# A change to a kernel

A Trainium2 kernel in raw Bass. Each change is traced through the code before it is run; then its result is given, and at the end why.

## The inputs

From the reference program:

~~~python
kernel_name = 'mk_gnn_ffn_d1_gnn_r8_9b7e7c'
~~~

The reference program's inputs, by name, type and shape:

~~~text
x: float32 [1250, 768]
src: int32 [21250]
dst: int32 [21250]
L0_gnn_W1: float32 [1024, 768]
L0_gnn_att_src1: float32 [8, 128]
L0_gnn_att_dst1: float32 [8, 128]
L0_gnn_b1: float32 [1024]
L0_gnn_W2: float32 [768, 1024]
L0_gnn_att_src2: float32 [1, 768]
L0_gnn_att_dst2: float32 [1, 768]
L0_gnn_b2: float32 [768]
L0_ffn_fc1_w: float32 [384, 768]
L0_ffn_fc1_b: float32 [384]
L0_ffn_fc2_w: float32 [768, 384]
L0_ffn_fc2_b: float32 [768]
L0_ffn_gate_pair: float32 [6, 2, 768]
L0_ffn_atom_in_w: float32 [5, 384, 768]
L0_ffn_atom_in_b: float32 [5, 384]
L0_ffn_atom_out_w: float32 [5, 768, 384]
L0_ffn_atom_out_b: float32 [5, 768]
L0_ffn_balance_bias: float32 [6, 2]
~~~

## The kernel

This version passes the check below. Parts that the changes do not touch are left out, as marked.

~~~python
from contextlib import ExitStack
import concourse.bass as bass
from concourse import mybir
F32 = mybir.dt.float32
F32R = mybir.dt.float32r
F16 = mybir.dt.float16
I32 = mybir.dt.int32
ACT = mybir.ActivationFunctionType
ALU = mybir.AluOpType
RMAX = bass.bass_isa.ReduceOp.max
N, D = 1250, 768
H, C = 8, 128
HC = H * C
FH = 384
NE = 21250
NP = 125
NT = N // NP
NG = NT // 2
GW = 2 * NP
# ... lines 20 to 30 left out
KD, KC, KF = D // 128, HC // 128, FH // 128
HALF = D // 2
NCLS, NATOM = 6, 5
TOK = 32
QW = D // 4
UNIT0, PIECE = 256, 128
UNITS = [range(0, 8), range(8, NATOM * KF)]
# ... lines 38 to 41 left out
FLOOR = -1e29
LATE = 6
# ... lines 44 to 49 left out
THIRDS = ((6, 0, 352), (7, 352, 704), (5, 704, WH))
# ... lines 51 to 84 left out
def down_bank(i, j):
    return 2 if (i, j) == (NG - 1, 1) else 6
def gnn_ffn_kernel(nc, x, src_cols, dst_cols, dst_rows, W1, W1T, as1T, ad1T, b1c, W2, W2T, as2T, ad2T,
# ... lines 88 to 94 left out
    with ctx:
        def sb(name, shape, dt=F32, where=ctx):
            return where.enter_context(nc.sbuf_tensor(name, shape, dt))
        def sem(name):
            return ctx.enter_context(nc.semaphore(name))
# ... lines 100 to 109 left out
        fc1b_sb = sb("fc1b_sb", [128, KF])
# ... lines 111 to 119 left out
        w_ctx.close()
        w_ctx = ExitStack()
        atom_w = [sb(f"atom_w{i}", [128, KD * FH], F32, w_ctx) for i in range(2)]
        tok_ctx = ExitStack()
        gp = sb("gp", [NCLS, 2, D], F32, tok_ctx)
        tok_ctx.close()
        tok_ctx = ExitStack()
        bo = sb("bo", [NCLS, 2, D], F32, tok_ctx)
        tok_ctx.close()
        tok_ctx = ExitStack()
        cw = sb("cw", [NCLS, 2, D], F32, tok_ctx)
        tok_ctx.close()
        w_ctx.close()
        w_ctx = ExitStack()
        w2_sb = sb("w2_sb", [128, KC, D + 2], F32, w_ctx)
        w_ctx.close()
        w2_lo = sb("w2_lo", [128, KC, D + 2], F32R)
        two_ctx = ExitStack()
        h2_hi = sb("h2_hi", [NP, NT, D], F32R, two_ctx)
        x5 = sb("x5", [NP, D], F32, two_ctx)
        lo_ctx = ExitStack()
        h1Tt_lo = [sb(f"h1Tt_lo{p}", [C, H, NP], F32R, lo_ctx) for p in range(2)]
# ... lines 142 to 149 stand in the diff
        wrow1 = sb("wrow1", [2 * H, D], F32, early)
        srci = sb("srci", [CE, NCH], I32, early)
# ... lines 152 to 196 left out
        whole = ExitStack()
# ... lines 198 to 202 left out
        whole = ExitStack()
# ... lines 204 to 212 left out
        p3 = ExitStack()
        asb = [sb("asb0", [128, 2, N], F32, p3), None]
        L = [sb(f"L{r}", [NP, N], F32, p3) for r in range(4)]
        asb[1] = sb("asb1", [128, 2, N], F32, p3)
# ... lines 217 to 228 left out
        PT = [sb(f"PT{s}", [NP, NT, GW], F32, p3) for s in range(2)]
        hT = sb("hT", [C, H, N], F32, p3)
        p3.close()
        p4 = ExitStack()
        w2_ctx = ExitStack()
        w2_hi = sb("w2_hi", [128, KC, D + 2], F32R, w2_ctx)
# ... lines 235 to 254 stand in the diff
        den5 = sb("den5", [NP, 2], F32, p4)
        dn5 = sb("dn5", [NP, 2], F32, p4)
        rden5 = sb("rden5", [NP, 2], F32, p4)
        stats5 = [sb(f"stats5_{j}", [NP, 2, 6], F32, p4) for j in range(2)]
        mv5 = [sb(f"mv5_{j}", [NP, 2], F32, p4) for j in range(2)]
# ... lines 260 to 267 stand in the diff
        nr = sb("nr", [NCLS, 3], F32, p4)
        sr = sb("sr", [NCLS, 3], F32, p4)
# ... lines 270 to 282 stand in the diff
        att1_in, att_in, w1n_in, w2n_in, w2_in = (sem(n) for n in ("att1_in", "att_in", "w1n_in", "w2n_in", "w2_in"))
        w1_in = [sem(f"w1_in{i}") for i in range(KD // 2)]
        ffn_in, bias_in, edges_in = sem("ffn_in"), sem("bias_in"), sem("edges_in")
# ... lines 286 to 310 left out
        nadh_done, stt_done, max_done, nm_ready = (sem(n) for n in ("nadh_done", "stt_done", "max_done", "nm_ready"))
        exp_done, tb_full, tb_evac, agg_done = (sem(n) for n in ("exp_done", "tb_full", "tb_evac", "agg_done"))
        dn_done, rden_ready, rden_turned, rden_rows = (
            sem(n) for n in ("dn_done", "rden_ready", "rden_turned", "rden_rows"))
        agg_out, rden_stored, scaled, relu_done = (sem(n) for n in ("agg_out", "rden_stored", "scaled", "relu_done"))
        rd_first, rd_in = sem("rd_first"), [sem(f"rd_in{p}") for p in range(2)]
# ... lines 317 to 330 stand in the diff
        atom_used, cls_in, hid_done = sem("atom_used"), sem("cls_in"), sem("hid_done")
        tokT_done, tok_saved, cand_read = sem("tokT_done"), sem("tok_saved"), sem("cand_read")
        pre_done, units_turned = sem("pre_done"), sem("units_turned")
# ... lines 334 to 340 stand in the diff
        @block.sync
        def _(sp):
# ... lines 343 to 345 left out
            def store_lc(t):
                sp.wait_ge(lc_done, t + 1)
                flat = lc_d.rearrange("n m -> (n m)")[t * NP * N:(t + 1) * NP * N]
# ... lines 349 to 372 left out
            sp.dma_start(fc1b_sb[:, :], fc1b).then_inc(bias_in, 16)
# ... lines 374 to 414 left out
            def store_reciprocals(m, h, rows, t0, t1):
                sp.wait_ge(rden_rows, m + 1)
                sp.dma_start(rden_d[ds(h, 1), t0 * NP:t1 * NP].rearrange("a (t n) -> (a t) n", t=t1 - t0),
                             rows.rearrange("t a n -> t (a n)")).then_inc(rden_stored, 16)
# ... lines 419 to 424 left out
            with sp.Fori(0, H // 2 - 1) as hh:
                for q in range(2):
# ... lines 427 to 431 left out
                    sp.wait_ge(agg_done, NG * (2 * hh + q) + NG)
                    load_features(q, 2 * hh + q + 2)
            sp.wait_ge(wattp, 3)
            sp.dma_start(w2_sb[:, :, 0:D], W2T.rearrange("(k p) n -> p k n", p=128)).then_inc(w2_in, 16)
            def load_reciprocals(t):
                if t >= 4:
                    sp.wait_ge(scaled, t - 1)
                to = (rdA if t < 2 else rdT)[t % 2]
# ... lines 440 to 454 left out
            def lc_load(n):
                if n > 0:
                    sp.wait_ge(max5, n)
                for a, b in ROWS:
                    sp.dma_start(LCt[a:b, :], lc_d[n * NP + a:n * NP + b, :]).then_inc(lct_in, 16)
            def out_store(i, j):
# ... lines 461 to 463 left out
                for a, b in ((first, first + CUT), (first + CUT, NP)):
                    sp.dma_start(out[t * NP + a:t * NP + b, :], x2f[j][a:b, :]).then_inc(out_stored[j], 16)
# ... lines 466 to 479 left out
            sp.dma_start(b2_sb[:, :], b2.to_broadcast([128, D])).then_inc(bias_in, 16)
            sp.dma_start(fc2b_sb[:, :], fc2b.to_broadcast([128, D])).then_inc(bias_in, 16)
            sp.dma_start(gp[:, :, :], gate_pair).then_inc(cls_in, 16)
            sp.dma_start(bal[:, :], balance).then_inc(cls_in, 16)
            sp.dma_start(fc1_sb[:, :, :], fc1T.rearrange("(k p) n -> p k n", p=128)).then_inc(ffn_in, 16)
# ... lines 485 to 487 left out
            sp.dma_start(fc2_sb[:, :, :], fc2T.rearrange("(k p) n -> p k n", p=128)).then_inc(ffn_in, 16)
            lc_load(4)
            sp.wait_ge(gate_step, 5)
            for r, rows in enumerate(([r for _, r in ATOM_SRC], [l for l, _ in ATOM_SRC])):
                for n in range(0, NCLS):
                    sp.dma_start(bo[n:n + 1, r, :], atom_outb[rows[n]:rows[n] + 1, :]).then_inc(bo_in, 16)
# ... lines 494 to 513 left out
            sp.dma_start(out[0:NCLS, :], tok_x[:, :]).then_inc(cls_stored, 16)
            sp.wait_ge(out_done[0], NG)
            for a, b in ROWS:
                sp.dma_start(out[N - GW + a:N - GW + b, :], x2f[0][a:b, :]).then_inc(out_stored[0], 16)
            sp.wait_ge(out_done[1], NG)
            for a, b in ROWS:
                sp.dma_start(out[N - NP + a:N - NP + b, 0:HALF], x2f[1][a:b, 0:HALF]).then_inc(out_stored[1], 16)
            sp.wait_ge(out_done[1], NG + 1)
            sp.dma_start(out[N - NP:N - NP + CUT, HALF:D], x2f[1][0:CUT, HALF:D]).then_inc(out_stored[1], 16)
# ... lines 523 to 526 left out
        def _(pool):
# ... lines 528 to 546 left out
            def scale_by_sums(t):
                p = t % 2
                pool.wait_ge(sq_ready, t)
                pool.tensor_scalar(var[p][:, :], mv[p][:, 1:2], 1.0 / D, LN_EPS, ALU.mult, ALU.add).then_inc(rstd_ready, 1)
# ... lines 551 to 567 left out
            pool.dma_start(row_d[:, :, ROWN:N], rows1[:, :, ROWN:N]).then_inc(rows_stored, 16)
# ... lines 569 to 574 left out
            def start_out(n):
# ... lines 576 to 578 left out
                pool.tensor_tensor(x2f[j][:, :], x2[j][:, :], fc2b_sb[0:NP, :], ALU.add).then_inc(x2f_done[j], 1)
# ... lines 580 to 591 left out
            pool.wait_ge(agg_done, NG * H)
# ... lines 593 to 600 left out
            pool.tensor_tensor(sr[:, :], sq[:, :], powers[0:NCLS, 1:4], ALU.pow).then_inc(gate_root, 1)
# ... lines 602 to 605 left out
        def _(act):
# ... lines 607 to 615 left out
            def normalise(t):
# ... lines 617 to 619 left out
                act.activation(xn[p][:, :], xin[p][:, :], ACT.Identity, bias=nmr[p][:, 0:1],
                               scale=rstd[:, t:t + 1]).then_inc(xn_ready, 1)
# ... lines 622 to 636 left out
            def log_counts(t):
                act.wait_ge(cnt_full, t + 1)
                freed(act, lc_stored[t % 2], TWO * (t // 2))
                for b in range(3):
                    c0, c1 = b * 2 * GW, min((b + 1) * 2 * GW, SUB * GW)
                    last = act.activation(LCw[t % 2][:, c0:c1], bank[b][0:NP, 0:c1 - c0], ACT.Ln,
                                          bias=tiny[:, 0:1], scale=2.0)
                last.then_inc(ln_done, 1)
            def features_out(t):
# ... lines 646 to 648 left out
                scale = 1.0
                if t in CENTRED:
                    act.wait_ge(rstd_ready, 2 * t + 1)
                    scale = rstd[:, t:t + 1]
# ... lines 653 to 665 left out
            def centre_first():
                act.wait_ge(stat_step, 3)
                act.activation(xn[0][:, :], xin[0][:, :], ACT.Identity, bias=nmr[0][:, 0:1], scale=1.0).then_inc(xn_ready, 1)
            def means(t):
# ... lines 670 to 673 left out
                act.activation(xn[p][:, :], xin[p][:, :], ACT.Identity, bias=0.0, scale=1.0,
                               accum_out=mv[p][:, 0:1]).then_inc(mean_step, 1)
                act.wait_ge(mean_step, 2 * t - 1)
                act.activation(stats[p][:, 0, 0:1], mv[p][:, 0:1], ACT.Copy, scale=-1.0 / D).then_inc(mean_step, 1)
                act.wait_ge(mean_step, 2 * t)
            def centre(t):
# ... lines 680 to 684 left out
                act.activation(xin[p][:, :], xn[p][:, :], ACT.Square, accum_out=mv[p][:, 1:2]).then_inc(sq_ready, 1)
            def squares(t):
                p = t % 2
                freed(act, rstd_ready, 2 * t - 4)
                act.activation(xn[p][:, :], xin[p][:, :], ACT.Square, bias=stats[p][:, 0, 0:1], scale=1.0,
                               accum_out=mv[p][:, 1:2]).then_inc(sq_ready, 1)
# ... lines 691 to 700 left out
            for k in range(KD):
                act.wait_ge(w1_in[k // 2], 16)
                act.copy(w1_hi[:, k, 0:HC], w1_sb[:, k, 0:HC]).then_inc(w1_hi_done, 1)
# ... lines 704 to 737 left out
            def exp(hh, k, first=False, last=False):
# ... lines 739 to 741 left out
                act.wait_ge(nm_ready, n + 1)
                for j in range(2):
                    r, t = (2 * k + j) % 4, 2 * g + j
                    e = act.activation(L[r][:, :], L[r][:, :], ACT.Exp, bias=nm[q][:, t:t + 1], scale=1.0,
                                       accum_out=den[q][:, t:t + 1])
                e.then_inc(exp_done, 1)
            def evac(hh, k, first=False, last=False):
# ... lines 749 to 752 left out
                for b in range(5):
                    act.wait_ge(tb_full, NG * n + b + 1)
                    if b == 0 and not (first and k - lag < 2):
                        act.wait_ge(agg_done, n + -1)
# ... lines 757 to 759 left out
            def rows_out_of(hh, k, first=False, last=False):
# ... lines 761 to 765 left out
                to = rlast[:, ds(hh if k else hh + -1, 1), 0:NP] if (t0, t1) == (LATE, NT) else None
                if to is None:
                    to = rrow[t0:t1, ds(h, 1), 0:NP]
                act.copy(to.rearrange("t a n -> t (a n)"), bank[4][0:t1 - t0, 0:NP]).then_inc(rden_rows, 1)
            def sums_out(hh, k, first=False, last=False):
# ... lines 771 to 778 left out
                act.wait_ge(agg_done, n + 1)
                act.copy(hT[:, ds(h, 1), g * GW:(g + 1) * GW].rearrange("c h n -> c (h n)"),
                         bank[2 + (k - lag) % 2][:, 0:GW]).then_inc(agg_out, 1)
# ... lines 782 to 796 left out
            act.wait_ge(watt_done, 6)
            act.wait_ge(tb_full, NG * NG * H)
# ... lines 799 to 805 stand in the diff
                    part = hT[:, h:h + 1, ds((2 * i + p) * NP, NP)].rearrange("c h n -> c (h n)")
                    r = act.activation(part, part, ACT.Relu, bias=b1_sb[:, h:h + 1], scale=1.0)
                r.then_inc(relu_done, 1)
            def tile_of_hT(p, i):
# ... lines 810 to 812 left out
                act.copy(h1Tt_hi[p][:, :, :], hT[:, :, ds((2 * i + p) * NP, NP)]).then_inc(tile_ready, 1)
            def h2_out(p, i):
                act.wait_ge(h2_full, 2 * i + (p + 1))
                for b in range(2):
                    c = act.copy(h2_hi[:, ds(2 * i + p, 1), b * HALF:(b + 1) * HALF].rearrange("p t n -> p (t n)"),
                                 bank[2 * p + b][0:NP, 0:HALF])
# ... lines 819 to 822 left out
            w2_higher(range(2, KC - 2))
            tile_of_hT(1, 0)
            w2_higher(range(KC - 2, KC))
# ... lines 826 to 830 left out
            act.wait_ge(agg_done, NG * H)
# ... lines 832 to 836 left out
            def slope_5(n):
# ... lines 838 to 841 left out
                    act.wait_ge(h2b_done, n + 1)
                act.activation(L5[j][:, :], as2[:, :], ACT.Identity, bias=nad2[:, n:n + 1], scale=SLOPE
# ... lines 844 to 857 stand in the diff
                for c in range(3):
                    act.wait_ge(y_full, 3 * i + c + 1)
                    act.copy(yT[:, 2 * c:2 * c + 2, :, :], bank[YBANK[c]][:, 0:2 * GW]
                             .rearrange("p (k j n) -> p k j n", k=2, j=2)).then_inc(y_evac, 1)
# ... lines 862 to 874 stand in the diff
                    last = act.copy(pre[0:rows, at0:at0 + PIECE], bank[7][0:rows, UNIT0 + at0:UNIT0 + at0 + PIECE])
                last.then_inc(pre_done, 1)
            def hidden_of_atoms(part):
                act.wait_ge(units_turned, part + 1)
                for c, u in enumerate(UNITS[part]):
                    at0 = TOK * (c % 4)
                    g = act.activation(hid[:, u, :], bank[c // 4][:, at0:at0 + NCLS], ACT.Gelu,
                                       bias=atom_b[:, u:u + 1], scale=1.0)
# ... lines 883 to 893 left out
            exp_5(2)
            exp_5(3)
# ... lines 896 to 901 stand in the diff
            hidden_of_atoms(0)
            exp_5(4)
# ... lines 904 to 924 left out
            act.dma_start(out[N - NP + CUT:N, HALF:D], x2f[1][CUT:NP, HALF:D]).then_inc(out_stored[1], 16)
        @block.tensor
        def _(pe):
# ... lines 928 to 1013 left out
            def products(t, parts=(0, 1, 2), pieces=None, count=None):
                whole = pieces in (None, THIRDS[2:])
# ... lines 1016 to 1110 left out
            def turn_bank(hh, k, b, first=False, last=False):
# ... lines 1112 to 1115 left out
                if b == 0:
                    pe.wait_ge(exp_done, n + 1)
# ... lines 1118 to 1134 left out
            def aggregate(hh, k, b, first=False, last=False):
# ... lines 1136 to 1152 left out
                if b == 4:
                    mm.then_inc(agg_done, 1)
# ... lines 1155 to 1170 left out
            for k in range(2 * NG):
# ... lines 1172 to 1180 left out
                if k == 8:
                    pe.wait_ge(tb_evac, NG * (k - 1))
                    for c in range(KC):
# ... lines 1184 to 1195 left out
            pe.wait_ge(tb_evac, NG * NG * H)
            def second_features(p, i):
# ... lines 1198 to 1204 stand in the diff
                    for k in range(KC):
                        if part < 2 and p == 0 and isinstance(i, int) and i == 0:
                            pe.wait_ge(split, k + 1)
                        for b, (c0, w) in enumerate(((0, HALF), (HALF, HALF + 2))):
                            mm = pe.matmul(bank[2 * p + b][0:NP, 0:w], rows[p][:, k, :], weights[:, k, c0:c0 + w],
                                           start=(part == 0 and k == 0), stop=(part == 2 and k == KC - 1))
# ... lines 1211 to 1229 left out
            for k in range(KC):
                mm = pe.matmul(bank[6][0:NP, 0:GW], watt2[:, k, 0:1].to_broadcast([128, NP]), hT[:, k, N - GW:N],
                               start=(k == 0), stop=(k == KC - 1))
            mm.then_inc(row_full, 1)
            spread_logits(1, NG - 2)
            second_features(0, NG - 1)
            second_features(1, NG - 1)
# ... lines 1237 to 1243 stand in the diff
                    pe.wait_ge(t5_evac, 5 * i + (b - 2))
                elif b == 2:
# ... lines 1246 to 1253 left out
                for s in range(2):
                    for j in range(2):
                        mm = pe.transpose(bank[T5BANK[i][b]][0:NP, (2 * s + j) * NP:(2 * s + j + 1) * NP],
                                          L5[j][:, (2 * b + s) * NP:(2 * b + s + 1) * NP], ident[0:NP, 0:NP])
                mm.then_inc(t5_full, 1)
            def turn_units(part):
                pe.wait_ge(pre_done, part + 1)
                for c in range(0, len(UNITS[part]), 4):
                    rows, at0 = TOK * min(4, len(UNITS[part]) - c), c // 4 * PIECE
                    mm = pe.transpose(bank[c // 4][:, 0:rows], pre[0:rows, at0:at0 + PIECE],
                                      ident[0:rows, 0:rows])
                mm.then_inc(units_turned, 1)
            TERMS = {"hh": (PT5_hi, h2_hi), "hl": (PT5_hi, h2_lo), "lh": (PT5_lo, h2_hi)}
            def add_5(i, j, b, term, sources):
                rows, features = TERMS[term]
# ... lines 1269 to 1295 left out
            def half_5(i, j, b):
                if j == 1 and b == 0:
                    freed(pe, x2_done[1], i)
                for term in ("hh", "hl", "lh"):
                    mm = add_5(i, j, b, term, range(NT))
# ... lines 1301 to 1307 stand in the diff
                    if c == 2:
# ... lines 1309 to 1319 left out
            def atom_units(part):
                pe.wait_ge(tokT_done, 1)
                units = UNITS[part]
                for c in range(0, len(units), 4):
                    four = units[c:c + 4]
                    for a in sorted({u // KF for u in four}):
                        pe.wait_ge(atom_in_sem[a % 3], 16 * (a // 3 + 1))
                    for k in range(KD):
                        for q, u in enumerate(four):
# ... lines 1329 to 1331 left out
                            mm = pe.matmul(bank[7][TOK * q:TOK * (q + 1), at0:at0 + PIECE], tokT[:, k, :],
                                           w[:, k, m * PIECE:(m + 1) * PIECE], start=(k == 0), stop=(k == KD - 1))
                mm.then_inc(atom_used, (2, NATOM - 2)[part])
            def ffn_up(i, part=None):
# ... lines 1336 to 1339 left out
                for m in range(KF):
                    for k in range(KD):
                        mm = pe.matmul(bank[6 + m // 2][:, (m % 2) * GW:(m % 2 + 1) * GW],
# ... lines 1343 to 1345 left out
                    if m > 0:
                        mm.then_inc(hid_full, 1)
            def ffn_down(i, j):
                if j == 0:
                    pe.wait_ge(gelu_done, 2 * i + 1)
                    if i < 2:
                        pe.wait_ge(pre_done, i + 1)
                elif i == NG - 1:
# ... lines 1354 to 1365 stand in the diff
                pe.wait_ge(pick_done, 12)
                atoms = (range(3, 5), range(0, 3))[r]
                for a in atoms:
                    s = NATOM + a
                    pe.wait_ge(atom_in_sem[s % 3], 16 * (s // 3 + 1))
                    w = atom_w[s % 3][:, :].rearrange("p (m n) -> p m n", m=KF)
                    for m in range(KF):
                        for c in range(4):
                            mm = pe.matmul(bank[0][32 * c:32 * c + NCLS, 0:QW], pick[:, a, m, :],
                                           w[:, m, c * QW:(c + 1) * QW], start=(a == atoms[0] and m == 0),
                                           stop=(a == atoms[-1] and m == KF - 1))
# ... lines 1377 to 1380 left out
            for i in range(1, NG):
# ... lines 1382 to 1385 left out
                if i == 1:
                    pe.wait_ge(ffn_in, 32)
# ... lines 1388 to 1401 left out
        def _(dve):
            def first_statistics():
# ... lines 1404 to 1411 left out
                dve.tensor_scalar(nmr[0][:, :], mv[0][:, 0:1], -1.0, None, ALU.mult).then_inc(stat_step, 1)
# ... lines 1413 to 1442 left out
            dve.tensor_scalar(qa[:, :], srcf[:, :], 1.0 / GW, 0.5 / GW - 0.5, ALU.mult, ALU.add).then_inc(edge_step, 1)
# ... lines 1444 to 1513 left out
            def mend(t):
                dve.wait_ge(ln_done, t + 1)
                v = LCw[t % 2][:, :]
                dve.scalar_tensor_tensor(v, v, 1e30, v, ALU.mult, ALU.min).then_inc(lc_done, 1)
            def first_column_out():
# ... lines 1519 to 1521 left out
                dve.tensor_scalar(nad1[:, :, 0], bank[5][0:NP, LOGIT0 + H:LOGIT0 + 2 * H], rstd[:, 0:1], SLOPE - 1.0,
                                  ALU.mult, ALU.mult).then_inc(col_done, 1)
            def column_scaled(t):
                dve.wait_ge(h1_out, t + 1)
                dve.tensor_scalar(nad1[:, :, t], cols[t % 2][:, H:2 * H], SLOPE - 1.0, None, ALU.mult).then_inc(col_done, 1)
            def rows_of(t):
# ... lines 1528 to 1530 left out
                dve.tensor_scalar(rows1[:, 1, t * NP:(t + 1) * NP], turned, SLOPE, None, ALU.mult).then_inc(rows_out, 1)
# ... lines 1532 to 1568 left out
            def watt2_out():
# ... lines 1570 to 1572 left out
                dve.tensor_copy(w2_sb[:, :, D:D + 2], both).then_inc(watt_done, 1)
# ... lines 1574 to 1585 left out
            for k in range(KD):
# ... lines 1587 to 1591 left out
                dve.tensor_tensor(w1_lo[:, k, 0:HC], w1_sb[:, k, 0:HC], w1_hi[:, k, 0:HC].bitcast(F32),
                                  ALU.subtract).then_inc(w1_lo_done, 1)
# ... lines 1594 to 1648 left out
            def reciprocals(hh, k, first=False, last=False):
# ... lines 1650 to 1653 left out
                dve.wait_ge(exp_done, NG * h + t1 // 2)
# ... lines 1655 to 1657 left out
            def logits(hh, k, first=False, last=False):
# ... lines 1659 to 1678 left out
                for j in range(2):
# ... lines 1680 to 1684 left out
                    dve.tensor_tensor_reduce(out=L[r][:, :], in0=L[r][:, :], in1=LC[:, t, :], scale=1.0,
                                             scalar=-3e38, op0=ALU.add, op1=ALU.max,
                                             accum_out=mx[q][:, t:t + 1]).then_inc(max_done, 1)
                dve.wait_ge(max_done, 2 * n + 2)
                dve.tensor_scalar(nm[q][:, 2 * g:2 * g + 2], mx[q][:, 2 * g:2 * g + 2], FLOOR, -1.0,
                                  ALU.max, ALU.mult).then_inc(nm_ready, 1)
# ... lines 1691 to 1701 left out
            with dve.Fori(1, H // 2) as hh:
                for k in range(2 * NG):
# ... lines 1704 to 1712 stand in the diff
                else:
                    dve.wait_ge(rd_in[p], 16 * i)
# ... lines 1715 to 1717 left out
                dve.tensor_tensor(part, part, by[p][:, :, :], ALU.mult).then_inc(scaled, 1)
# ... lines 1719 to 1726 left out
            for p in range(2):
                scale(p, 0)
                finish(p)
            w2_lower(range(0, KC))
# ... lines 1731 to 1748 left out
            def tile_lower(p, i):
                dve.wait_ge(tile_ready, 2 * i + (p + 1))
                dve.tensor_tensor(h1Tt_lo[p][:, :, :], hT[:, :, ds((2 * i + p) * NP, NP)],
                                  h1Tt_hi[p][:, :, :].bitcast(F32), ALU.subtract).then_inc(tile_lo_done, 1)
# ... lines 1753 to 1757 left out
            scale(1, 1)
# ... lines 1759 to 1761 left out
            with dve.Fori(1, NG - 1) as i:
                scale(0, i + 1)
# ... lines 1764 to 1766 left out
                scale(1, i + 1)
# ... lines 1768 to 1770 left out
            row_of(bank[6], NT - 2, N - GW, GW)
            row_of(bank[5], NT - 1, N - GW - NP, NP)
            def lower_5(i):
                for b in range(5):
                    dve.wait_ge(t5_high, 5 * i + b + 1)
                    dve.tensor_tensor(PT5_lo[:, 2 * b:2 * b + 2, :],
# ... lines 1777 to 1783 stand in the diff
            def mask_5(n):
                j = n % 2
                dve.wait_ge(slope5, n + 1)
                dve.tensor_tensor(L5[j][:, :], L5[j][:, :], as2[:, :], ALU.max).then_inc(stt5, 1)
                dve.wait_ge(stt5, n + 1)
                dve.wait_ge(lct_in, TWO * (n + 1))
                alone(dve)
                dve.tensor_tensor_reduce(out=L5[j][:, :], in0=L5[j][:, :], in1=LCt[:, :], scale=1.0,
# ... lines 1792 to 1801 stand in the diff
                    dve.wait_ge(x2f_done[j], i)
                for b in range(2):
                    c = slice(b * HALF, (b + 1) * HALF)
                    s = dve.scalar_tensor_tensor(x2[j][:, c], bank[2 + 2 * j + b][0:NP, 0:HALF], rden5[:, j:j + 1],
                                                 x5[:, c], ALU.mult, ALU.add)
                s.then_inc(x2_done[j], 1)
                dve.wait_ge(x2_done[j], i + 1)
                for b in range(2):
                    s = dve.bn_stats(stats5[j][:, b, :], x2[j][:, b * HALF:(b + 1) * HALF])
# ... lines 1811 to 1817 left out
                if not first:
# ... lines 1819 to 1824 stand in the diff
                for b in range(2):
                    c = slice(b * HALF, (b + 1) * HALF)
                    if b == 1 and (i, j) == (NG - 1, 1):
                        dve.wait_ge(ffn_full, 2 * NG + 1)
                    s = dve.tensor_tensor(x2f[j][:, c], bank[down_bank(i, j) + b][0:NP, 0:HALF], x2f[j][:, c], ALU.add)
# ... lines 1830 to 1832 left out
            def link(ins):
                steps[0] += 1
                ins.then_inc(gate_step, 1)
                dve.wait_ge(gate_step, steps[0])
            def save_tokens():
                dve.wait_ge(y_ready, 1)
                dve.tensor_copy(tok_x[:, :], x2[0][0:NCLS, :]).then_inc(tok_saved, 1)
            def gate_logits():
                dve.wait_ge(cls_in, 16 * 3)
                dve.wait_ge(tok_saved, 1)
                y = y5[0][0:NCLS, :]
# ... lines 1844 to 1850 stand in the diff
                link(dve.tensor_scalar(lg[0][:, :], nr[:, 1:3], nr[:, 0:1], None, ALU.mult))
                link(dve.reciprocal(lg[1][:, :], lg[0][:, :]))
                link(dve.tensor_tensor(lg[2][:, :], dots[:, :], lg[1][:, :], ALU.mult))
                link(dve.tensor_tensor(lg[0][:, :], lg[2][:, :], bal[:, :], ALU.add))
                link(dve.tensor_reduce(g1[0][:, :], lg[0][:, :], mybir.AxisListType.X, ALU.max))
                link(dve.tensor_scalar(lg[1][:, :], lg[0][:, :], g1[0][:, 0:1], None, ALU.subtract))
            def gate_weights():
                dve.wait_ge(gate_exp, 1)
                link(dve.tensor_reduce(g1[1][:, :], lg[2][:, :], mybir.AxisListType.X, ALU.add))
                link(dve.reciprocal(g1[2][:, :], g1[1][:, :]))
                link(dve.tensor_scalar(lg[3][:, :], lg[2][:, :], g1[2][:, 0:1], None, ALU.mult))
                link(dve.tensor_tensor(g1[3][:, :], lg[3][:, 1:2], lg[3][:, 0:1], ALU.is_gt))
                link(dve.tensor_scalar(g1[4][:, :], g1[3][:, :], -1.0, 1.0, ALU.mult, ALU.add))
                link(dve.tensor_tensor(g1[5][:, :], g1[3][:, :], lg[3][:, 1:2], ALU.mult))
                link(dve.tensor_tensor(g1[0][:, :], g1[4][:, :], lg[3][:, 0:1], ALU.mult))
                dve.wait_ge(bo_in, 16 * 2 * NCLS)
                for r, weight in ((0, g1[0]), (1, g1[5])):
                    link(dve.scalar_tensor_tensor(tok_x[:, :], bo[:, r, :], weight[:, 0:1], tok_x[:, :], ALU.mult, ALU.add))
# ... lines 1869 to 1875 left out
            def add_route(r, used, weight):
                dve.wait_ge(atom_used, used)
                for c in range(4):
                    s = dve.tensor_copy(cw[:, r, c * QW:(c + 1) * QW], bank[0][32 * c:32 * c + NCLS, 0:QW])
                s.then_inc(cand_read, 1)
                dve.wait_ge(cand_read, 2 - r)
                return dve.scalar_tensor_tensor(tok_x[:, :], cw[:, r, :], weight[:, 0:1], tok_x[:, :],
                                                ALU.mult, ALU.add)
# ... lines 1884 to 1895 left out
            norm_5(0, 1, first=True)
            reciprocals_5(1)
# ... lines 1898 to 1903 stand in the diff
            lower_5(2)
            out_5(0, 1)
# ... lines 1906 to 1911 stand in the diff
            lower_5(3)
            out_5(1, 1)
            reciprocals_5(3)
            pick_hidden()
# ... lines 1916 to 1921 stand in the diff
            norm_5(3, 1)
            lower_5(4)
# ... lines 1924 to 1933 stand in the diff
    import numpy as np
    import concourse.bacc as bacc
# ... lines 1936 to 1938 left out
    fed = {
# ... lines 1940 to 1952 left out
        "b2": a["L0_gnn_b2"].reshape(1, D),
# ... lines 1954 to 1974 left out
~~~

## The check

Each version is built for the chip and then run in the instruction-level simulator with its race detector on. The run must end, and the outputs must be finite and agree with the reference within bounds. A version can fail by a data race, a semaphore race, a deadlock, NaN or inf, wrong values, a read of memory that it has not written, or a refusal by the build. The simulator fills memory that was never written with NaN and refuses most reads of bytes that still belong to an earlier tile. The race detector takes semaphore waits and drains, with what follows from them, as order. Queue order serves between TensorE's matmuls and transposes, except in the row-tile case below; on another engine it does not order a compute instruction's write after an earlier compute instruction's read, whatever the distance. It also counts as data races, when nothing orders them, two engines on one PSUM bank and 32-partition quadrant, reads included; two matmuls from different row tiles of one tiling mode into one bank and quadrant; and two Pool instructions in which different Q7 cores both read or both write the same 16 partitions, the cores being counted from each operand's start partition. A wait on an engine's compute instruction covers its earlier compute instructions. Most reads of SBUF or PSUM bytes last written under another tensor's name are refused, padding included.

## Change 1, to the kernel above

~~~diff
--- before.py
+++ after.py
@@ -142,8 +142,12 @@
         rdT = [sb(f"rdT{p}", [C, H, NP], F32, lo_ctx) for p in range(2)]
         lo_ctx.close()
         atom_w.append(sb("atom_w2", [128, KD * FH], F32, two_ctx))
-        gT = sb("gT", [128, KF, GW], F32, two_ctx)
+        whole = ExitStack()
+        gT = sb("gT", [128, KF, GW], F32, whole)
+        whole.close()
+        gT_lo = sb("gT_lo", [128, KF, GW], F32R, two_ctx)
         tok_x = sb("tok_x", [NCLS, D], F32, two_ctx)
+        tokT = sb("tokT", [128, KD, TOK], F32, two_ctx)
         two_ctx.close()
         early = ExitStack()
         pad0 = sb("pad0", [NP, 6 * N], F32, early)
@@ -235,20 +239,23 @@
         w2_ctx.close()
         x2 = [sb(f"x2_{j}", [NP, D], F32, p4) for j in range(2)]
         fc1_sb = sb("fc1_sb", [128, KD, FH], F32, p4)
-        fc2_sb = sb("fc2_sb", [128, KF, D], F32, p4)
+        whole = ExitStack()
+        fc2_sb = sb("fc2_sb", [128, KF, D], F32, whole)
+        whole.close()
+        fc2_lo = sb("fc2_lo", [128, KF, D], F32R, p4)
         pad5 = sb("pad5", [128, 16], F32, p4)
         hi_ctx = ExitStack()
         h1Tt_hi = [sb(f"h1Tt_hi{p}", [C, H, NP], F32R, hi_ctx) for p in range(2)]
         hi_ctx.close()
         b2_sb = sb("b2_sb", [128, D], F32, p4)
         fc2b_sb = sb("fc2b_sb", [128, D], F32, p4)
-        pad6 = sb("pad6", [128, 464], F32, p4)
+        pre = sb("pre", [128, 2 * PIECE], F32, p4)
+        hid = sb("hid", [128, NATOM * KF, NCLS], F32, p4)
+        pad6 = sb("pad6", [128, 112], F32, p4)
         L5 = [sb(f"L5_{j}", [NP, N], F32, p4) for j in range(2)]
         LCt = sb("LCt", [NP, N], F32, p4)
         as2 = sb("as2", [NP, N], F32, p4)
-        pad7 = sb("pad7", [NP, N], F32, p4)
         h2_lo = sb("h2_lo", [NP, NT, D], F32R, p4)
-        scr = sb("scr", [NCLS, D], F32, p4)
         as2c = [sb(f"as2c{p}", [NP, 1], F32, p4) for p in range(2)]
         mx5 = sb("mx5", [NP, 2], F32, p4)
         nm5 = sb("nm5", [NP, 2], F32, p4)
@@ -260,8 +267,6 @@
         var5 = [sb(f"var5_{j}", [NP, 1], F32, p4) for j in range(2)]
         rstd5 = [sb(f"rstd5_{j}", [NP, 1], F32, p4) for j in range(2)]
         atom_b = sb("atom_b", [128, NATOM * KF], F32, p4)
-        tokT = sb("tokT", [128, KD, TOK], F32, p4)
-        hid = sb("hid", [128, NATOM * KF, NCLS], F32, p4)
         pick = sb("pick", [128, NATOM, KF, NCLS], F32, p4)
         bal = sb("bal", [NCLS, 2], F32, p4)
         sq = sb("sq", [NCLS, 3], F32, p4)
@@ -270,13 +275,13 @@
         dots = sb("dots", [NCLS, 2], F32, p4)
         lg = [sb(f"lg{i}", [NCLS, 2], F32, p4) for i in range(4)]
         g1 = [sb(f"g1_{i}", [NCLS, 1], F32, p4) for i in range(6)]
-        pad4 = sb("pad4", [128, 368], F32, p4)
+        fc2_hi = sb("fc2_hi", [128, KF, D], F32R, p4)
         PT5_hi = sb("PT5_hi", [NP, NT, GW], F32R, p4)
         PT5_lo = sb("PT5_lo", [NP, NT, GW], F32R, p4)
         x2f = [sb(f"x2f{j}", [NP, D], F32, p4) for j in range(2)]
         y5 = [sb(f"y5_{j}", [NP, D], F32, p4) for j in range(2)]
         yT = sb("yT", [128, KD, 2, NP], F32, p4)
-        pre = sb("pre", [128, 2 * PIECE], F32, p4)
+        gT_hi = sb("gT_hi", [128, KF, GW], F32R, p4)
         p4.close()
         bank = [ctx.enter_context(nc.psum_tensor(f"bank{b}", [128, 512], F32)) for b in range(8)]
         consts_made = sem("consts_made")
@@ -317,14 +322,15 @@
         tile_ready, h2_full, h2a_done, h2b_done = (sem(n) for n in ("tile_ready", "h2_full", "h2a_done", "h2b_done"))
         row_full, row_out = sem("row_full"), sem("row_out")
         lct_in, bo_in, t5_high = sem("lct_in"), sem("bo_in"), sem("t5_high")
-        slope5, stt5, max5, nm5_ready, exp5 = (sem(n) for n in ("slope5", "stt5", "max5", "nm5_ready", "exp5"))
+        slope5, stt5, max5 = sem("slope5"), sem("stt5"), sem("max5")
         t5_full, t5_evac, y_full, y_evac = sem("t5_full"), sem("t5_evac"), sem("y_full"), sem("y_evac")
-        dn5_done, rden5_done, agg5 = sem("dn5_done"), sem("rden5_done"), sem("agg5")
+        dn5_done, rden5_done = sem("dn5_done"), sem("rden5_done")
         x5_in, xb_done = sem("x5_in"), sem("xb_done")
         x2_done = [sem(f"x2_done{j}") for j in range(2)]
         ln_step, y_ready = sem("ln_step"), sem("y_ready")
         x2f_done = [sem(f"x2f_done{j}") for j in range(2)]
         hid_full, gelu_done, ffn_full = sem("hid_full"), sem("gelu_done"), sem("ffn_full")
+        gelu_kept, gelu_lower = sem("gelu_kept"), sem("gelu_lower")
         out_done = [sem(f"out_done{j}") for j in range(2)]
         out_stored = [sem(f"out_stored{j}") for j in range(2)]
         atom_in_sem = [sem(f"atom_in_sem{i}") for i in range(3)]
@@ -334,7 +340,7 @@
         pick_zero, pick_done, gate_step, cls_done, cls_stored = (
             sem(n) for n in ("pick_zero", "pick_done", "gate_step", "cls_done", "cls_stored"))
         gate_exp, gate_root = sem("gate_exp"), sem("gate_root")
-        w2_hi_done, w2_lo_done, tile_lo_done = sem("w2_hi_done"), sem("w2_lo_done"), sem("tile_lo_done")
+        hi_done, lo_done, tile_lo_done = sem("hi_done"), sem("lo_done"), sem("tile_lo_done")
         w1_hi_done, w1_lo_done, xT_lo_done = sem("w1_hi_done"), sem("w1_lo_done"), sem("xT_lo_done")
         powers_set, rstd5_ready = sem("powers_set"), sem("rstd5_ready")
         block = ctx.enter_context(nc.Block())
@@ -799,7 +805,7 @@
             act.wait_ge(stt_done, NT * H)
             def w2_higher(ks):
                 for k in ks:
-                    act.copy(w2_hi[:, k, :], w2_sb[:, k, :]).then_inc(w2_hi_done, 1)
+                    act.copy(w2_hi[:, k, :], w2_sb[:, k, :]).then_inc(hi_done, 1)
             def finish(p, i):
                 act.wait_ge(scaled, 2 * i + (p + 1))
                 for h in range(H):
@@ -844,14 +850,14 @@
                                ).then_inc(slope5, 1)
             def exp_5(n):
                 j = n % 2
-                act.wait_ge(nm5_ready, n + 1)
+                act.wait_ge(nm_ready, NG * H + n + 1)
                 act.activation(L5[j][:, :], L5[j][:, :], ACT.Exp, bias=nm5[:, j:j + 1], scale=1.0,
-                               accum_out=den5[:, j:j + 1]).then_inc(exp5, 1)
+                               accum_out=den5[:, j:j + 1]).then_inc(exp_done, 1)
             def evac_5(i, first=False):
                 for b in range(5):
                     act.wait_ge(t5_full, 5 * i + b + 1)
                     if b == 0 and not first:
-                        act.wait_ge(agg5, 2 * i)
+                        act.wait_ge(agg_done, NG * H + 2 * i)
                     act.copy(PT5_hi[:, 2 * b:2 * b + 2, :],
                              bank[T5BANK[i][b]][0:NP, 0:2 * GW].rearrange("p (s n) -> p s n", s=2)).then_inc(t5_high, 1)
             def ffn_5(i, tokens=False):
@@ -862,13 +868,21 @@
                 if tokens:
                     act.wait_ge(y_evac, 3)
                     act.copy(tokT[:, :, :], yT[:, :, 0, 0:TOK]).then_inc(tokT_done, 1)
+                def gelu(to, m):
+                    return act.activation(to[:, m, :], bank[6 + m // 2][:, (m % 2) * GW:(m % 2 + 1) * GW], ACT.Gelu,
+                                          bias=fc1b_sb[:, m:m + 1], scale=1.0)
+                act.wait_ge(hid_full, 2 * i + 1)
+                gelu(gT_hi, 0)
+                gelu(gT_hi, 1)
+                gelu(gT, 0)
+                gelu(gT, 1).then_inc(gelu_done, 1)
+                act.wait_ge(hid_full, 2 * i + 2)
+                gelu(gT_hi, 2).then_inc(gelu_done, 1)
+                gelu(gT, 2).then_inc(gelu_kept, 1)
+            def split_fc2():
+                act.wait_ge(ffn_in, 32)
                 for m in range(KF):
-                    if m != 1:
-                        act.wait_ge(hid_full, 2 * i + 1 + m // 2)
-                    g = act.activation(gT[:, m, :], bank[6 + m // 2][:, (m % 2) * GW:(m % 2 + 1) * GW], ACT.Gelu,
-                                       bias=fc1b_sb[:, m:m + 1], scale=1.0)
-                    if m > 0:
-                        g.then_inc(gelu_done, 1)
+                    act.copy(fc2_hi[:, m, :], fc2_sb[:, m, :]).then_inc(hi_done, 1)
             def units_out(part):
                 for c in range(0, len(UNITS[part]), 4):
                     rows, at0 = TOK * min(4, len(UNITS[part]) - c), c // 4 * PIECE
@@ -896,6 +910,7 @@
             evac_5(1)
             slope_5(4)
             slope_5(5)
+            split_fc2()
             ffn_5(0, tokens=True)
             units_out(0)
             act.wait_ge(cls_in, 16 * 3)
@@ -1198,7 +1213,7 @@
                 pe.wait_ge(tile_ready, 2 * i + (p + 1))
                 freed(pe, h2a_done, 2 * i + (p - 1))
                 freed(pe, h2b_done, 2 * i + (p - 1))
-                for part, (rows, weights, split) in enumerate(((h1Tt_hi, w2_hi, w2_hi_done), (h1Tt_hi, w2_lo, w2_lo_done),
+                for part, (rows, weights, split) in enumerate(((h1Tt_hi, w2_hi, hi_done), (h1Tt_hi, w2_lo, lo_done),
                                                                (h1Tt_lo, w2_hi, None))):
                     if part == 2:
                         pe.wait_ge(tile_lo_done, 2 * i + (p + 1))
@@ -1237,7 +1252,7 @@
             pe.wait_ge(row_out, NT - 1)
             def turn_5(i, b):
                 if b == 0:
-                    pe.wait_ge(exp5, 2 * i + 2)
+                    pe.wait_ge(exp_done, NG * H + 2 * i + 2)
                 if i == 0:
                     pe.wait_ge(h2b_done, NT - 1)
                 elif b >= 3:
@@ -1301,7 +1316,7 @@
                     if term == "hh" and (i, j, b) == (1, 0, 1):
                         turn_y(0)
                 if b == 1:
-                    mm.then_inc(agg5, 1)
+                    mm.then_inc(agg_done, 1)
             def turn_y(i):
                 pe.wait_ge(y_ready, 2 * i + 2)
                 for c in range(3):
@@ -1354,12 +1369,21 @@
                     pe.wait_ge(x2_done[0], NG)
                 else:
                     pe.wait_ge(out_done[0], i + 1)
+                if (i, j) == (0, 0):
+                    pe.wait_ge(hi_done, KC + KF)
+                    pe.wait_ge(lo_done, KC + KF)
                 for b in range(2):
-                    for m in range(KF):
-                        if j == 0 and b == 0 and m == 2:
-                            pe.wait_ge(gelu_done, 2 * i + 2)
-                        mm = pe.matmul(bank[down_bank(i, j) + b][0:NP, 0:HALF], gT[:, m, j * NP:(j + 1) * NP],
-                                       fc2_sb[:, m, b * HALF:(b + 1) * HALF], start=(m == 0), stop=(m == KF - 1))
+                    if j == 0 and b == 1:
+                        pe.wait_ge(gelu_kept, i + 1)
+                    for part, (rows, weights) in enumerate(((gT_hi, fc2_hi), (gT_hi, fc2_lo), (gT_lo, fc2_hi))):
+                        if j == 0 and b == 0 and part == 2:
+                            pe.wait_ge(gelu_lower, i + 1)
+                        for m in range(KF):
+                            if j == 0 and b == 0 and part == 0 and m == 2:
+                                pe.wait_ge(gelu_done, 2 * i + 2)
+                            mm = pe.matmul(bank[down_bank(i, j) + b][0:NP, 0:HALF], rows[:, m, j * NP:(j + 1) * NP],
+                                           weights[:, m, b * HALF:(b + 1) * HALF], start=(part == 0 and m == 0),
+                                           stop=(part == 2 and m == KF - 1))
                     if b == 1 or (i, j) == (NG - 1, 1):
                         mm.then_inc(ffn_full, 1)
             def candidates(r):
@@ -1704,9 +1728,9 @@
                     step(hh, k)
             def w2_lower(ks):
                 for k in ks:
-                    dve.wait_ge(w2_hi_done, k + 1)
+                    dve.wait_ge(hi_done, k + 1)
                     dve.tensor_tensor(w2_lo[:, k, :], w2_sb[:, k, :], w2_hi[:, k, :].bitcast(F32), ALU.subtract
-                                      ).then_inc(w2_lo_done, 1)
+                                      ).then_inc(lo_done, 1)
             def scale(p, i):
                 if isinstance(i, int) and i == 0:
                     dve.wait_ge(rd_first, 16 * 2)
@@ -1777,7 +1801,7 @@
                                       bank[T5BANK[i][b]][0:NP, 0:2 * GW].rearrange("p (s n) -> p s n", s=2),
                                       PT5_hi[:, 2 * b:2 * b + 2, :].bitcast(F32), ALU.subtract).then_inc(t5_evac, 1)
             def reciprocals_5(i):
-                dve.wait_ge(exp5, 2 * i + 2)
+                dve.wait_ge(exp_done, NG * H + 2 * i + 2)
                 dve.tensor_scalar(dn5[:, :], den5[:, :], EPS, None, ALU.add).then_inc(dn5_done, 1)
                 dve.wait_ge(dn5_done, i + 1)
                 dve.reciprocal(rden5[:, :], dn5[:, :]).then_inc(rden5_done, 1)
@@ -1792,10 +1816,10 @@
                                          scalar=-3e38, op0=ALU.add, op1=ALU.max,
                                          accum_out=mx5[:, j:j + 1]).then_inc(max5, 1)
                 dve.wait_ge(max5, n + 1)
-                dve.tensor_scalar(nm5[:, j:j + 1], mx5[:, j:j + 1], FLOOR, -1.0, ALU.max, ALU.mult).then_inc(nm5_ready, 1)
+                dve.tensor_scalar(nm5[:, j:j + 1], mx5[:, j:j + 1], FLOOR, -1.0, ALU.max, ALU.mult).then_inc(nm_ready, 1)
             def norm_5(i, j, first=False):
                 n = 3 * (2 * i + j)
-                dve.wait_ge(agg5, 2 * i + (j + 1))
+                dve.wait_ge(agg_done, NG * H + 2 * i + (j + 1))
                 dve.wait_ge(xb_done, 2 * i + (j + 1))
                 dve.wait_ge(rden5_done, i + 1)
                 if not first:
@@ -1819,6 +1843,17 @@
                     dve.wait_ge(y_full, 3 * i)
                 dve.tensor_scalar(y5[j][:, :], x2[j][:, :], mv5[j][:, 0:1], rstd5[j][:, 0:1],
                                   ALU.subtract, ALU.mult).then_inc(y_ready, 1)
+            def lower_gelu(i):
+                dve.wait_ge(gelu_done, 2 * i + 1)
+                dve.tensor_tensor(gT_lo[:, 0:2, :], gT[:, 0:2, :], gT_hi[:, 0:2, :].bitcast(F32), ALU.subtract)
+                dve.wait_ge(gelu_kept, i + 1)
+                dve.tensor_tensor(gT_lo[:, 2, :], gT[:, 2, :], gT_hi[:, 2, :].bitcast(F32), ALU.subtract
+                                  ).then_inc(gelu_lower, 1)
+            def lower_fc2():
+                for m in range(KF):
+                    dve.wait_ge(hi_done, KC + m + 1)
+                    dve.tensor_tensor(fc2_lo[:, m, :], fc2_sb[:, m, :], fc2_hi[:, m, :].bitcast(F32), ALU.subtract
+                                      ).then_inc(lo_done, 1)
             def out_5(i, j):
                 dve.wait_ge(ffn_full, 2 * i + (j + 1))
                 dve.wait_ge(x2f_done[j], i + 1)
@@ -1844,7 +1879,7 @@
                 for in0, in1, to in ((y, y, sq[:, 0:1]), (gp[:, 0, :], gp[:, 0, :], sq[:, 1:2]),
                                      (gp[:, 1, :], gp[:, 1, :], sq[:, 2:3]),
                                      (y, gp[:, 0, :], dots[:, 0:1]), (y, gp[:, 1, :], dots[:, 1:2])):
-                    link(dve.tensor_tensor_reduce(out=scr[:, :], in0=in0, in1=in1, scale=1.0, scalar=0.0,
+                    link(dve.tensor_tensor_reduce(out=L5[0][0:NCLS, 0:D], in0=in0, in1=in1, scale=1.0, scalar=0.0,
                                                   op0=ALU.mult, op1=ALU.add, accum_out=to))
                 dve.wait_ge(gate_root, 1)
                 link(dve.tensor_scalar(nr[:, :], sr[:, :], NORM_EPS, None, ALU.max))
@@ -1898,6 +1933,8 @@
             gate_logits()
             mask_5(4)
             norm_5(1, 0)
+            lower_fc2()
+            lower_gelu(0)
             out_5(0, 0)
             mask_5(5)
             norm_5(1, 1)
@@ -1906,6 +1943,7 @@
             reciprocals_5(2)
             mask_5(6)
             norm_5(2, 0)
+            lower_gelu(1)
             out_5(1, 0)
             mask_5(7)
             norm_5(2, 1)
@@ -1916,6 +1954,7 @@
             gate_weights()
             mask_5(8)
             norm_5(3, 0)
+            lower_gelu(2)
             out_5(2, 0)
             link(add_route(1, NATOM + 3, g1[5]))
             mask_5(9)
@@ -1924,10 +1963,12 @@
             out_5(2, 1)
             reciprocals_5(4)
             norm_5(4, 0)
+            lower_gelu(3)
             out_5(3, 0)
             add_route(0, NATOM + 5, g1[0]).then_inc(cls_done, 1)
             norm_5(4, 1)
             out_5(3, 1)
+            lower_gelu(4)
             for j in range(2):
                 out_5(4, j)
 def kernel(**inputs):
~~~

### Trace

1. The hunks, in order.
- Layout A: `gT` goes into a stack closed at once. `gT_lo` (F32R, same shape) opens after it, so at the same address. `tokT` moves into `two_ctx`.
- Layout B: `fc2_sb` is closed at once and `fc2_lo` opens over it. `pre` and `hid` take over space from `pad6`, `pad7` and `scr` go, and `h2_lo` shifts.
- Layout C: `tokT` and `hid` leave. `pad4` becomes `fc2_hi`, and `pre` becomes `gT_hi`.
- Semaphores: `nm5_ready`, `exp5` and `agg5` fold into `nm_ready`, `exp_done` and `agg_done`. `w2_hi_done` and `w2_lo_done` become `hi_done` and `lo_done`. `gelu_kept` and `gelu_lower` are new.
- ACT: `exp_5` and `evac_5` get new counts. `ffn_5` runs six Gelus instead of three. `split_fc2` is new.
- PE: `turn_5` waits a new count, `half_5` increments `agg_done`, and `ffn_down` runs three parts.
- DVE: `reciprocals_5`, `mask_5` and `norm_5` get new counts. `lower_gelu` and `lower_fc2` are new. `gate_logits` writes its discarded product to `L5[0][0:NCLS, 0:D]`.

2. Folded semaphores. NG = 5 and H = 8, so NG*H = 40. `nm_ready` rises once per `logits` group, 40 in all. `mask_5(n)` makes it 41+n, and `exp_5(n)` waits 40+n+1. `exp_done` likewise reaches 40, and `turn_5(0,0)` waits 42, after two `exp_5`. `agg_done` reaches 40, then `half_5` adds one for each b == 1. `norm_5(0,0)` waits 41 and `evac_5(1)` waits 42. Each keeps a single incrementing engine (DVE, ACT, PE). The counts agree.

3. `hi_done` and `lo_done`. KC = 8 and KF = 3. `w2_higher` gives 8 on ACT and `split_fc2` gives 9, 10, 11. `lower_fc2` waits 9, 10, 11. `lo_done` goes 8 to 11, all on DVE. `ffn_down(0,0)` waits 11 on both. The counts close.

4. fc2 in place. `fc2_lo[:, m, :]` is written over `fc2_sb[:, m, :]`, the same 768 columns, read elementwise by the same instruction. The ACT read of `fc2_sb` is ordered before it by `dve.wait_ge(hi_done, KC + m + 1)`. F32R outputs feed the matmuls, so the operands match in kind. `split_fc2` reads only after `ffn_in` reaches 32, which is both loads.

5. Gelu, first trip. ACT waits `hid_full` 1 and writes `gT_hi` 0,1 and `gT` 0,1, then `gelu_done` 1. After `hid_full` 2 it writes `gT_hi` 2 (`gelu_done` 2) and `gT` 2 (`gelu_kept` 1). `lower_gelu(0)` waits 1 on `gelu_done`, then 1 on `gelu_kept`. `ffn_down(0,0)` b=0 writes bank 6 after `gelu_done` 1, which covers all four reads of bank 6. b=1 writes bank 7 only after `gelu_kept` 1, the last read of bank 7. There is no bank conflict here.

6. Could ACT rewrite `gT` while DVE still reads it, or DVE rewrite `gT_lo` while PE reads it? `lower_gelu(1)` stands after `out_5(0,1)`, which waited `ffn_full` 2. `lower_gelu(4)` stands after `out_5(3,1)`, which waited 8. So the down matmuls of the earlier pair are complete. The new Gelus wait on a later `hid_full`, but the full order of PE calls around `ffn_up` is left out. If `ffn_up(i+1)` follows `ffn_down(i,1)`, the chain through `gelu_lower` closes it.

7. Could `lower_gelu(0)` on DVE wait on something that waits on DVE? It needs `gelu_kept` 1, from `ffn_5(0)`, which needs `y_full` and `hid_full`. `y_ready` of pair 0 came earlier, from `norm_5(0,0)` and `norm_5(0,1)`. `ffn_up` does not use fc2. `lower_fc2` comes before it, and `split_fc2` comes before `ffn_5(0)`. No cycle is visible.

8. `gate_logits` scratch. Formerly `scr` was private. Now five `tensor_tensor_reduce` write `L5[0]`, rows 0 to 5, columns 0 to 767. Who else uses `L5[0]` then? For even n, `slope_5(n)` on ACT writes it, then `mask_5`, `exp_5` and the transposes of `turn_5` use it. DVE order is `reciprocals_5(1)`, `gate_logits()`, `mask_5(4)`. ACT order is `evac_5(1)`, `slope_5(4)`, `slope_5(5)`, `split_fc2()`, `ffn_5(0, tokens=True)`.

9. Is the earlier contents (n = 2) finished? `reciprocals_5(1)` waits `exp_done` 44, so `exp_5(2)` is done. The transposes of pair 1 are followed by `t5_high` 10 if `lower_5(1)` stands in the left-out lines before; `norm_5(1,0)` needs its result, so it must. The old use closes.

10. Is the next use (n = 4) after the scratch? `slope_5(4)` overwrites all of `L5[0]` and gives `slope5` 5. DVE waits for `slope5` 5 only inside `mask_5(4)`, after `gate_logits`. Inside `gate_logits` the waits are `cls_in` 48 and `tok_saved` 1, then `gate_step` from `link`. None names `slope5`. In the other direction the added hunk gives `slope_5` no wait on `gate_step`. ACT reaches `slope_5(4)` right after `evac_5(1)`, which rests on `agg_done` 42 and the transposes of pair 1. A few lines of `slope_5` are left out, but they are not changed, and before this change nothing in that function had a reason to wait for the gate. The printed code therefore leaves two engines writing rows 0 to 5 of `L5[0]` with no order.

11. Effect on values. If the slope comes first, the products overwrite 768 columns of six rows. `mask_5(4)` then takes `ALU.max` of them with `as2`, and those attention rows of tile 4 are wrong. If the slope comes second, the numbers are right, since the scratch is never read. The likely time order favours the slope being early: `gate_logits` follows `norm_5(0,1)` and `reciprocals_5(1)`, while `slope_5(4)` needs only the evacuation. The detector meets the unordered write pair before any final comparison.

12. Layout. `pre` takes 256 and `hid` 15*6 = 90 words, and `pad6` keeps 112: 458 against 464. `pad7` removal moves `h2_lo`, and `tokT` now lies in `two_ctx`. What lies beneath in earlier phases depends on lines left out, so no fault is claimed. All operands of the new DVE subtractions are in SBUF at start partition 0, so quadrants agree.

13. Weighing. The counters and the in-place splits close. The scratch in `L5[0]` stands open: DVE writes of `gate_logits` against the ACT write of `slope_5(4)`. It should be reported as a data race, with wrong values behind it. The only doubt is an unseen wait in `slope_5`.

Verdict before the run: it fails with a data race (chance of passing: 15 in 100).

### Result

The version failed with a data race.

~~~text
RaceCondition: Single-core race (core 0)
WRITE(L5_0) without proper synchronization with prior op WRITE(L5_0) which is Activation instruction #639, but this WRITE is only synchronized with Activation instructions through #638.
Prior Instruction I-1749 : ACT Activation wait:S[t5_full]>=10 out=[dt.float32@L5_0_set:[[1250, 125], [1, 1250]]] in=[dt.float32@as2_set:[[1250, 125], [1, 1250]], dt.float32@nad2_set+4:[[10, 125], [1, 1]], 0.2, 0] func=ActivationFunctionType.Identity  update:S[slope5]++1
Current Instruction I-9778 : DVE TENSOR_TENSOR_REDUCE wait:S[tok_saved]>=1 out=[dt.float32@L5_0_set:[[1250, 6], [1, 768]], dt.float32@sq_set:[[3, 6], [1, 1]]] in=[dt.float32@y5_0_set:[[768, 6], [1, 768]], dt.float32@y5_0_set:[[768, 6], [1, 768]], 0, 1] isa_opcode=174 verify=True op_name=TENSOR_TENSOR_REDUCE rd1_en=True subdim=0 shape=CustomDveShape.TTSS imm2=0.0 row=2 perf_max=0 stateful=False 
~~~

## Trying a fix

Step 10 found this. The message's unsynchronized pair is DVE I-9778, the square of `y5[0]` into `L5[0]`, and ACT I-1749, `slope_5(4)`, instruction #639. DVE holds ACT only through #638. The scratch line set it off; `slope_5(4)` has to wait for `gate_step` 5, the last of the five products.

~~~diff
--- before.py
+++ after.py
@@ -909,4 +909,5 @@
             exp_5(3)
             evac_5(1)
+            act.wait_ge(gate_step, 5)
             slope_5(4)
             slope_5(5)
~~~

The five linked products finish before ACT writes the next logits, and `mask_5(4)` still waits for `slope5`. The count 5 matches the wait before the `bo` loads; the older use of `L5[0]` is covered by the order through #638. The new risk is a deadlock if a left-out load behind `cls_in` needs later ACT work, which is unlikely. A second fault in the layout or in left-out counts may also have been hidden. Chance of passing: 77 in 100.

The patched version passed the check.

The pass confirms that the wait for `gate_step` 5 orders the five products before `slope_5(4)` without a deadlock in this run; the patched version was not run on a chip. The patch cures the fault. It also holds more than the fault needs: `slope_5(5)`, `split_fc2()` and `ffn_5(0)` now queue behind the products as well. `split_fc2()` uses no `L5` tile, so it could stand before the wait. The forecast's cover for the older use of `L5[0]` rests on left-out lines, and the check found no race there.

## Why change 1 failed

The rule is the check's: a write of one engine over another's needs a path of semaphore waits or drains, and the likely order in time is none. Before the change the private `scr` protected these lines, as ACT had no write there.

The values can go wrong on a chip too: the Trainium skill, on its page "Trainium Architecture — The Big Picture", calls unsynchronised concurrent access to the same memory by its independent engines a real hazard.

The trace in hindsight. The forecast was right, and step 10 decided it. Its list "`cls_in` 48 and `tok_saved` 1, then `gate_step`" leaves out the printed `dve.wait_ge(gate_root, 1)`, but that wait stands after the five products and orders nothing before them. Step 5 calls the read before `gelu_kept` 1 the last read of bank 7, which is false for the first trip: `units_out(0)` on ACT reads `bank[7]` after `ffn_5(0)`. That read is covered by the printed `pe.wait_ge(pre_done, i + 1)` in `ffn_down`, so the step's conclusion of no bank conflict holds. Step 10 assumed that the unseen lines of `slope_5` hold no wait that orders it after the gate; the reported race settles this. Steps 6, 9 and 12 rested partly on left-out lines. The patched version keeps the new Gelu splits and the layout and passed with them.

To carry over. When a private scratch is replaced by a slice of a working buffer, find that buffer's next uses on other engines, writes and reads, as well as its last ones, and look for a path of semaphore waits or drains between the scratch writes and each of them.
